# A change to a kernel

A Trainium2 kernel in Tile for eight cores. Each change is traced through the code before it is run; then its result is given, and at the end why.

## The reference

~~~python
import numpy as np
import jax
import jax.numpy as jnp
def _softmax(x, axis=-1):
    return jax.nn.softmax(x, axis=axis)
def _gelu(x):
    return jax.nn.gelu(x, approximate=True)
def _silu(x):
    return jax.nn.silu(x)
def _sigmoid(x):
    return jax.nn.sigmoid(x)
def _layernorm(x, axis=-1, eps=1e-05):
    m = jnp.mean(x, axis=axis, keepdims=True)
    v = jnp.var(x, axis=axis, keepdims=True)
    return (x - m) / jnp.sqrt(v + eps)
def _scatter_add(tgt, idx, src, axis=0):
    return tgt.at[idx].add(src)
def _segment_sum(src, seg, n):
    return jax.ops.segment_sum(src, seg, n)
kernel_name = 'mk_cond_resid_d1_seqx_r8_198ce9'
def setup_float32(seed: int=0):
    np.random.seed(seed)
    _w = jnp.asarray
    def _rec_inputs():
        import jax
        import jax.numpy as jnp
        _rk = jax.random.key(0)
        x = 7.22e-05 + 1 * jax.random.normal(jax.random.fold_in(_rk, 1), (32, 128, 128), jnp.float32)
        _lenS = 128 - jax.random.randint(jax.random.fold_in(_rk, 7), (32,), 0, max(1, 128 // 4) + 1, jnp.int32)
        _lenS2 = 128 - jax.random.randint(jax.random.fold_in(_rk, 8), (32,), 0, max(1, 128 // 4) + 1, jnp.int32)
        cond_8 = -0.104238 + 1.01173 * jax.random.normal(jax.random.fold_in(_rk, 11), (32, 8), jnp.float32)
        return (x, cond_8)
    x, cond_8 = _rec_inputs()
    def _L0_cond_setup():
        import jax, jax.numpy as jnp
        import numpy as np
        TOP_K = 2
        NUM_MOE_LAYERS = 12
        def _gemma_mlp(x, gate_w, up_w, down_w):
            g = jnp.einsum('bsh,hi->bsi', x, gate_w)
            u = jnp.einsum('bsh,hi->bsi', x, up_w)
            return jnp.einsum('bsi,ih->bsh', jax.nn.gelu(g, approximate=True) * u, down_w)
        key = jax.random.key(0)
        ks = jax.random.split(key, 8)
        B, S, H, I, E = (32, 32, 128, 512, 8)
        std = 0.02
        return {'x': jax.random.normal(ks[0], (B, S, H), jnp.float32), 'router_logits': jax.random.normal(ks[1], (B, E), jnp.float32), 'skill_gate': jax.random.normal(ks[2], (E, H, I), jnp.float32) * std, 'skill_up': jax.random.normal(ks[3], (E, H, I), jnp.float32) * std, 'skill_down': jax.random.normal(ks[4], (E, I, H), jnp.float32) * std, 'shared_gate': jax.random.normal(ks[5], (H, I), jnp.float32) * std, 'shared_up': jax.random.normal(ks[6], (H, I), jnp.float32) * std, 'shared_down': jax.random.normal(ks[7], (I, H), jnp.float32) * std}
    _L0_cond_all = _L0_cond_setup()
    _L0_cond_in = {k: v for k, v in _L0_cond_all.items() if k in ('skill_gate', 'skill_up', 'skill_down', 'shared_gate', 'shared_up', 'shared_down')}
    del _L0_cond_all
    return {'x': x, 'cond_8': cond_8, 'L0_cond_skill_gate': _L0_cond_in['skill_gate'], 'L0_cond_skill_up': _L0_cond_in['skill_up'], 'L0_cond_skill_down': _L0_cond_in['skill_down'], 'L0_cond_shared_gate': _L0_cond_in['shared_gate'], 'L0_cond_shared_up': _L0_cond_in['shared_up'], 'L0_cond_shared_down': _L0_cond_in['shared_down']}
def reference_float32(x, cond_8, L0_cond_skill_gate, L0_cond_skill_up, L0_cond_skill_down, L0_cond_shared_gate, L0_cond_shared_up, L0_cond_shared_down):
    import jax
    import jax.numpy as jnp
    def _L0_cond_ref(x, router_logits, skill_gate, skill_up, skill_down, shared_gate, shared_up, shared_down):
        import jax, jax.numpy as jnp
        import numpy as np
        TOP_K = 2
        NUM_MOE_LAYERS = 12
        def _gemma_mlp(x, gate_w, up_w, down_w):
            g = jnp.einsum('bsh,hi->bsi', x, gate_w)
            u = jnp.einsum('bsh,hi->bsi', x, up_w)
            return jnp.einsum('bsi,ih->bsh', jax.nn.gelu(g, approximate=True) * u, down_w)
        B = x.shape[0]
        E = skill_gate.shape[0]
        rw = jax.nn.softmax(router_logits.astype(jnp.float32), axis=-1)
        w, sel = jax.lax.top_k(rw, TOP_K)
        w = w / w.sum(axis=-1, keepdims=True)
        w = w.astype(x.dtype)
        scale = 1.0 / NUM_MOE_LAYERS
        w = scale * w + (1.0 - scale) * jax.lax.stop_gradient(w)
        dense_w = jnp.zeros((B, E), x.dtype).at[jnp.arange(B)[:, None], sel].add(w)
        def step(acc, params):
            g, u, d, we = params
            return (acc + we[:, None, None] * _gemma_mlp(x, g, u, d), None)
        out, _ = jax.lax.scan(step, jnp.zeros_like(x), (skill_gate, skill_up, skill_down, dense_w.T))
        out = out + _gemma_mlp(x, shared_gate, shared_up, shared_down)
        return out
    x = x + _L0_cond_ref(x, cond_8, L0_cond_skill_gate, L0_cond_skill_up, L0_cond_skill_down, L0_cond_shared_gate, L0_cond_shared_up, L0_cond_shared_down)
    return x
_drawn_inputs = setup_float32
def setup_float32(seed=0):
    import zlib
    import numpy as np
    out = dict(_drawn_inputs(seed))
    spreads = {}
    factors = {'cond_8': 7.115,
     'L0_cond_skill_gate': 6.409,
     'L0_cond_skill_up': 6.323,
     'L0_cond_skill_down': 6.326,
     'L0_cond_shared_gate': 4.734,
     'L0_cond_shared_up': 4.652,
     'L0_cond_shared_down': 4.649}
    for name, (base, spread) in spreads.items():
        noise = np.random.default_rng([zlib.crc32(name.encode()), seed]).standard_normal(out[name].shape)
        drawn = base * np.exp(spread * noise) if base else spread * noise
        out[name] = jnp.asarray(drawn.astype(out[name].dtype))
    for name, factor in factors.items():
        out[name] = (out[name] * factor).astype(out[name].dtype)
    return out
def setup_inputs():
    return {k: jnp.asarray(v).astype(jnp.bfloat16) for k, v in setup_float32(0).items()}
def reference(**inputs):
    out = reference_float32(**{k: v.astype(jnp.float32) for k, v in inputs.items()})
    return jax.tree.map(lambda v: v.astype(jnp.bfloat16), out)
~~~

## The kernel

This version passes the check below.

~~~python
from concourse import mybir, bass
from concourse.libnrt import PhysicalAddress, logical_to_physical_core_id
from concourse.kernels.custom_comms.operand import get_peer_info
from concourse.masks import make_identity
PAIR = ("core_a", "core_b")
E = mybir.EngineType
BF = mybir.dt.bfloat16
F32 = mybir.dt.float32
I32 = mybir.dt.int32
U32 = mybir.dt.uint32
ACTF = mybir.ActivationFunctionType
ALU = mybir.AluOpType
def input_shard_spec():
    return {
        "x": (PAIR, None, None),
        "cond_8": (PAIR, None),
        "L0_cond_skill_gate": (None, None, "hbm"),
        "L0_cond_skill_up": (None, None, "hbm"),
        "L0_cond_skill_down": (None, "hbm", None),
        "L0_cond_shared_gate": (None, "hbm"),
        "L0_cond_shared_up": (None, "hbm"),
        "L0_cond_shared_down": ("hbm", None),
    }
def _address(arm, rank):
    base = arm.logical - arm.logical % 8
    return PhysicalAddress.from_phys(
        logical_to_physical_core_id(base + rank, arm.node_id_4), arm.node_id_4
    )
def _route(arm, rank):
    p = get_peer_info(arm.pa, _address(arm, rank))
    return dict(pid=p.peer_pid, routing_id=p.peer_routing_id, dma_engine_mask=p.peer_dma_mask)
def _engines(src_pa, dst_pa):
    return get_peer_info(src_pa, dst_pa).peer_dma_mask.bit_count()
def kernel(tc, ins, outs):
    nc = tc.nc
    out = outs[0]
    x, cond = ins["x"], ins["cond_8"]
    with (
        tc.sbuf_pool(name="sb", bufs=1) as pool,
        tc.sbuf_pool(name="act", bufs=6) as apool,
        tc.psum_pool(name="psg", bufs=2) as gpool,
        tc.psum_pool(name="psu", bufs=3) as upool,
        tc.psum_pool(name="acc", bufs=1) as cpool,
    ):
        xn = pool.tile([128, 1024], BF, name="xn")
        ident = pool.tile([128, 128], BF, name="ident")
        cb = pool.tile([8, 8], BF, name="cb")
        sg = pool.tile([128, 256], BF, name="sg")
        su = pool.tile([128, 256], BF, name="su")
        sd = pool.tile([128, 2, 128], BF, name="sd")
        wgu = pool.tile([128, 2, 8 * 256], BF, name="wgu")
        wd = pool.tile([128, 8 * 256], BF, name="wd")
        sgu = {b: pool.tile([128, 2, 256], BF, name=f"sgu{b}") for b in range(1, 8)}
        sdn = {b: pool.tile([128, 256], BF, name=f"sdn{b}") for b in range(8)}
        xT = pool.tile([128, 2, 512], BF, name="xT")
        xw = pool.tile([128, 2, 2, 512], BF, name="xw")
        mx = pool.tile([8, 8], BF, name="mx")
        mi = pool.tile([8, 8], U32, name="mi")
        place = pool.tile([8, 12], BF, name="place")
        vals = pool.tile([8, 4], BF, name="vals")
        spread = pool.tile([8, 4, 12], BF, name="spread")
        ones = pool.tile([8, 128], BF, name="ones")
        dd = pool.tile([128, 8], F32, name="dd")
        th = pool.tile([128, 8], F32, name="th")
        wts = pool.tile([128, 16], F32, name="wts")
        offs = pool.tile([128, 16], I32, name="offs")
        junk = pool.tile([128, 512], BF, name="junk")
        jact = pool.tile([128, 1], F32, name="jact")
        part = [pool.tile([128, 128], BF, name=f"part{i}") for i in range(4)]
        recv = [pool.tile([128, 128], BF, name=f"recv{i}") for i in range(4)]
        ys = [pool.tile([128, 128], BF, name=f"y{i}") for i in range(4)]
        gat = [pool.tile([64, 8, 2, 128], BF, name=f"gat{i}") for i in range(4)]
        nc.sync.dma_start(
            out=xn[:].rearrange("p (g f) -> p g f", g=2),
            in_=x.rearrange("b s h -> (b s h)").rearrange("(g p f) -> p g f", g=2, p=128),
        )
        nc.sync.dma_start(out=cb[:], in_=cond[:, :])
        nc.sync.dma_start(out=sg[:], in_=ins["L0_cond_shared_gate"][:, :])
        nc.sync.dma_start(out=su[:], in_=ins["L0_cond_shared_up"][:, :])
        Wv = wgu[:].rearrange("p g (e f) -> p g e f", e=8)
        for e in (slice(0, 2), slice(2, 4), slice(4, 6), slice(6, 8)):
            nc.sync.dma_start(out=Wv[:, 0, e], in_=ins["L0_cond_skill_gate"][e].rearrange("e h i -> h e i"))
        nc.sync.dma_start(
            out=sd[:], in_=ins["L0_cond_shared_down"].rearrange("(p c) h -> p c h", c=2)
        )
        nc.sync.dma_start(out=Wv[:, 1], in_=ins["L0_cond_skill_up"].rearrange("e h i -> h e i"))
        nc.sync.dma_start(
            out=wd[:].rearrange("p (e f) -> p e f", e=8),
            in_=ins["L0_cond_skill_down"].rearrange("e (p c) h -> p e (c h)", c=2),
        )
        nc.vector.memset(junk[:], 0.0)
        make_identity(nc, ident[:])
        nc.scalar.activation(jact[:], junk[:, 0:1], ACTF.Gelu_apprx_tanh)
        own_p = nc.tensor.partition_id() & 1
        accP = cpool.tile([128, 512], F32, name="accP")
        accO = [cpool.tile([128, 256], F32, name=f"accO{i}") for i in range(2)]
        def own_acc(i):
            return (accP, 0) if i == 3 else (accO[i % 2], i // 2 * 128)
        with tc.collective(
            replica_groups=[list(range(8))],
            shared_outs=[t[:] for t in recv + gat],
            sems=8,
        ) as cc, tc.manual_schedule(engines={E.PE, E.DVE, E.Activation, E.Pool}):
            jp = gpool.tile([128, 512], F32, name="g")
            for _ in range(5):
                nc.tensor.matmul(jp[:, 0:512], lhsT=junk[:, 0:128], rhs=junk[:], start=True, stop=True)
            xps = [upool.tile([128, 512], F32, name="u"), accP]
            for s in range(2):
                xv = xps[s][:].rearrange("h (b o p e) -> h e o b p", b=4, o=2, e=2)
                g = 1 - own_p if s == 0 else own_p
                for j in range(4):
                    nc.tensor.matmul(
                        xv[:, j // 2, j % 2], lhsT=xn[:, bass.ds(g * 512 + j * 128, 128)], rhs=ident[:],
                        start=True, stop=True,
                    )
            nc.vector.memset(ones[:], 1.0)
            nc.vector.tensor_copy(place[:, 0:8], ident[0:8, 0:8])
            nc.vector.tensor_copy(place[:, 8:12], ident[0:8, 0:4])
            nc.vector.max(out=mx[:], in_=cb[:])
            nc.vector.max_index(out=mi[:], in_max=mx[:], in_values=cb[:])
            nc.vector.tensor_copy(vals[:, 2:4], mx[:, 0:2])
            nc.vector.tensor_scalar(vals[:, 0:2], mi[:, 0:2], 256, None, op0=ALU.mult)
            nc.vector.tensor_tensor(
                out=spread[:], in0=place[:].unsqueeze(1).to_broadcast([8, 4, 12]),
                in1=vals[:].unsqueeze(2).to_broadcast([8, 4, 12]), op=ALU.mult,
            )
            routes = accO[0]
            nc.tensor.matmul(
                routes[:, 0:32].rearrange("p (v b) -> p v b", v=4), lhsT=ones[:],
                rhs=spread[:, :, bass.ds((1 - own_p) * 4, 8)], start=True, stop=True,
            )
            for i in range(2):
                nc.scalar.copy(xT[:, 0, i * 256:(i + 1) * 256], xps[0][:, i * 256:(i + 1) * 256])
            nc.vector.tensor_copy(offs[:], routes[:, 0:16])
            nc.vector.tensor_copy(dd[:], routes[:, 16:24])
            nc.vector.tensor_tensor(out=dd[:], in0=dd[:], in1=routes[:, 24:32], op=ALU.subtract)
            nc.vector.tensor_copy(xT[:, 1, 0:256], xps[1][:, 0:256])
            def scale_x(s, ks):
                for k in ks:
                    nc.gpsimd.tensor_tensor(
                        out=xw[:, s, k, :].rearrange("h (b t) -> h b t", b=4),
                        in0=xT[:, s, :].rearrange("h (b t) -> h b t", b=4),
                        in1=wts[:, k * 8 + s * 4:k * 8 + (s + 1) * 4].unsqueeze(2).to_broadcast([128, 4, 128]),
                        op=ALU.mult,
                    )
            def offsets(engine, first, end):
                _, vals = nc.values_load_multi_w_load_instructions(
                    offs[0:1, first:end], engines=[engine], min_val=0, max_val=7 * 256,
                    skip_runtime_bounds_check_because="an index that max_index finds among 8 columns, times 256",
                )
                return list(vals)
            off_v, off_g, off_a, off_p = {}, {}, {}, {}
            by_act, by_dve, by_pool = (nc.scalar.copy, off_a), (nc.vector.tensor_copy, off_v), (nc.gpsimd.tensor_copy, off_g)
            def fetch_gu(b, by):
                copy, off = by
                copy(sgu[b][:], wgu[:, :, bass.ds(off[b], 256)])
            def fetch_part(b, by, which):
                copy, off = by
                copy(sgu[b][:, which], wgu[:, which, bass.ds(off[b], 256)])
            def fetch_down(b, by):
                copy, off = by
                copy(sdn[b][:], wd[:, bass.ds(off[b], 256)])
            def gate_up(b, k, which, c):
                if k == 0 or b == 0:
                    return wgu[:, which, c:][:, bass.ds(off_p[b, k], 128, 2)]
                return sgu[b][:, which, c:256:2]
            def down_w(b, k, c):
                if k == 0 or b == 1:
                    return wd[:, c * 128:][:, bass.ds(off_p[b, k], 128)]
                return sdn[b][:, c * 128:(c + 1) * 128]
            started = set()
            def down(bank, lo, n, lhsT, rhs, stop=False):
                nc.tensor.matmul(
                    bank[:, lo:lo + n], lhsT=lhsT, rhs=rhs, start=bank.name not in started, stop=stop,
                    skip_group_check=True,
                )
                started.add(bank.name)
            units = [("s", 0, 0, 0, 256), ("s", 0, 0, 256, 256), ("s", 0, 1, 0, 512)]
            units += [("s", 1, c, 0, 512) for c in range(2)]
            ALL = ((0, 0), (1, 0), (0, 1), (1, 1))
            units += [("r", s, b, ALL) for s, b in ((0, 0), (0, 1), (0, 2), (1, 0), (0, 3), (1, 1))]
            units += [("r", 1, 2, ((k, 0), (k, 1))) for k in range(2)]
            units += [("r", 1, 3, ((k, 0), (k, 1))) for k in range(2)]
            hs = {}
            def weigh():
                nc.scalar.activation(th[:], dd[:], ACTF.Tanh, scale=0.5)
                nc.vector.tensor_scalar(wts[:, 0:8], th[:], 0.5, 0.5, op0=ALU.mult, op1=ALU.add)
                nc.vector.tensor_scalar(wts[:, 8:16], th[:], -0.5, 0.5, op0=ALU.mult, op1=ALU.add)
            acts = {}
            def products(u, which, dst, fill):
                kind, s, i = u[:3]
                if kind == "s":
                    t0, width = u[3:]
                    nc.tensor.matmul(
                        dst[:, 0:width], lhsT=(sg, su)[which][:, i:256:2], rhs=xT[:, s, t0:t0 + width],
                        start=True, stop=True,
                    )
                    return width
                t = slice(i * 128, (i + 1) * 128)
                for q, (k, c) in enumerate(u[3]):
                    nc.tensor.matmul(
                        dst[:, q * 128:(q + 1) * 128], lhsT=gate_up(s * 4 + i, k, which, c),
                        rhs=xw[:, s, k, t] if which else xT[:, s, t], start=True, stop=True,
                    )
                    if fill:
                        for each in fill.pop(0):
                            each()
                return 128 * len(u[3])
            def gate_stage(u, fill):
                gp = gpool.tile([128, 512], F32, name="g")
                width = products(u, 0, gp, fill)
                a = apool.tile([128, 512], BF, name="a")
                nc.scalar.activation(a[:, 0:width], gp[:, 0:width], ACTF.Gelu_apprx_tanh)
                acts[u] = a
            def mult_stage(u, fill):
                up = upool.tile([128, 512], F32, name="u")
                width = products(u, 1, up, fill)
                h = apool.tile([128, 512], BF, name="h")
                nc.vector.tensor_tensor(
                    out=h[:, 0:width], in0=up[:, 0:width], in1=acts.pop(u)[:, 0:width], op=ALU.mult
                )
                hs[u] = h
            def up_stage(u, fill=(), between=()):
                fill = list(fill)
                gate_stage(u, fill)
                for each in between:
                    each()
                mult_stage(u, fill)
            def shared_down(u, tokens=range(4)):
                _, s, i, t0, width = u
                h = hs[u]
                for q in range(width // 128):
                    if t0 // 128 + q in tokens:
                        bank, lo = (accP, t0 + q * 128) if s == 0 else own_acc(q)
                        yield lambda bank=bank, lo=lo, q=q: down(bank, lo, 128, h[:, q * 128:(q + 1) * 128], sd[:, i, :])
            def down_stage(u):
                kind, s, i = u[:3]
                if kind == "s":
                    for each in shared_down(u):
                        each()
                    return
                h = hs.pop(u)
                b = s * 4 + i
                bank, lo = (accP, i * 128) if s == 0 else own_acc(i)
                order = list(enumerate(u[3]))
                if s == 0:
                    order.sort(key=lambda each: each[1])
                for q, (k, c) in order:
                    last = k == 1 and c == 1 and (s == 0 and i == 3 or s == 1 and i > 0)
                    down(bank, lo, 128, h[:, q * 128:(q + 1) * 128], down_w(b, k, c), stop=last)
                if s == 0:
                    nc.scalar.copy(part[i][:], bank[:, lo:lo + 128])
            def add_shared(i):
                started.discard(accP.name)
                for u in S[3:]:
                    for each in shared_down(u, (i,)):
                        each()
            def add_residual(i):
                bank, lo = own_acc(i)
                down(bank, lo, 128, xT[:, 1, i * 128:(i + 1) * 128], ident[:])
            def add_recv(i):
                bank, lo = own_acc(i)
                down(bank, lo, 128, ident[:], recv[i][:])
            def pull(i, copy):
                bank, lo = own_acc(i)
                copy(ys[i][:], bank[:, lo:lo + 128])
            def pull_sum(i):
                bank, lo = own_acc(i)
                nc.vector.tensor_tensor(out=ys[i][:], in0=bank[:, lo:lo + 128], in1=recv[i][:], op=ALU.add)
            def home(arm, i):
                r = arm.logical % 8
                for o in range(2):
                    cc.remote_dma(
                        gat[i][:, r, o, :], ys[i][o * 64:(o + 1) * 64, :], remote_sem=cc.sems[4 + i], **_route(arm, 0)
                    )
            def to_peer(arm, p):
                to = _route(arm, arm.logical % 8 ^ 1)
                cc.remote_dma(recv[p][:], part[p][:], remote_sem=cc.sems[p], **to)
                return to["dma_engine_mask"].bit_count()
            act, dve = nc.scalar.copy, nc.vector.tensor_copy
            S, R, O, H = units[:5], units[5:11], units[11:13], units[13:]
            up_stage(S[0], between=[weigh])
            up_stage(S[1])
            nc.scalar.copy(xT[:, 1, 256:512], xps[1][:, 256:512])
            scale_x(0, (0, 1))
            scale_x(1, (0, 1))
            off_g.update(zip(range(2, 8), offsets(E.Pool, 10, 16)))
            for j, v in enumerate(offsets(E.PE, 0, 10)):
                off_p[j % 8, j // 8] = v
            up_stage(S[2])
            off_v.update(zip(range(2, 5), offsets(E.DVE, 10, 13)))
            off_a.update(zip(range(2), offsets(E.Activation, 8, 10)))
            down_stage(S[0])
            up_stage(S[3])
            up_stage(S[4])
            fetch_gu(2, by_dve)
            fetch_gu(5, by_pool)
            fetch_down(2, by_pool)
            fetch_gu(6, by_pool)
            for each in shared_down(S[1]):
                each()
            fetch_part(1, by_act, 0)
            add_residual(0)
            up_stage(R[0], fill=[
                (lambda: add_residual(1),), (lambda: add_residual(2),), *((each,) for each in shared_down(S[2])),
            ])
            fetch_part(1, by_act, 1)
            fetch_gu(4, by_dve)
            up_stage(R[1], fill=[
                (), *((each,) for each in shared_down(S[3], range(3))), (),
                *((each,) for each in shared_down(S[4], range(3))),
            ])
            fetch_gu(3, by_dve)
            fetch_down(0, by_act)
            up_stage(R[2])
            down_stage(R[0])
            up_stage(R[3])
            down_stage(R[1])
            for arm in tc.SwitchCoreId([E.Pool], n=128):
                for p in range(2):
                    k = to_peer(arm, p)
            for p in range(4):
                cc.wait_inc(cc.sems[p], k, acquire=[recv[p][:]])
            fetch_down(4, by_pool)
            fetch_gu(7, by_pool)
            fetch_down(3, by_pool)
            for b in range(5, 8):
                fetch_down(b, by_pool)
            up_stage(R[4])
            up_stage(R[5])
            down_stage(R[2])
            add_recv(0)
            down_stage(R[3])
            pull(0, act)
            up_stage(O[0])
            up_stage(O[1])
            down_stage(R[4])
            gate_stage(H[0], [])
            down_stage(R[5])
            pull_sum(1)
            gate_stage(H[1], [])
            mult_stage(H[0], [])
            mult_stage(H[1], [])
            add_recv(2)
            down_stage(O[0])
            down_stage(O[1])
            pull(2, act)
            add_shared(3)
            add_residual(3)
            down_stage(H[0])
            add_recv(3)
            down_stage(H[1])
            pull(3, act)
            outv = out.rearrange("(r b) (p o) h -> b p r (o h)", b=4, o=2)
            for arm in tc.SwitchCoreId([E.Pool, E.SP], n=128):
                to_peer(arm, 2)
                home(arm, 0)
                to_peer(arm, 3)
                for b in range(1, 4):
                    home(arm, b)
                if arm.logical % 8 == 0:
                    total = 2 * sum(_engines(_address(arm, q), arm.pa) for q in range(8))
                    for b in range(4):
                        cc.wait_inc(cc.sems[4 + b], total, acquire=[gat[b][:]])
                        nc.sync.dma_start(out=outv[b], in_=gat[b][:].rearrange("p r o h -> p r (o h)"))
~~~

## The check

Each version is built for the chip and then run in the instruction-level simulator with its race detector on. The run must end, and the outputs must be finite and agree with the reference within bounds. A version can fail by a data race, a semaphore race, a deadlock, NaN or inf, wrong values, a read of memory that it has not written, or a refusal by the build. The simulator fills memory that was never written with NaN and refuses most reads of bytes that still belong to an earlier tile. Tile gives a tile its slot at its first write; tiles of one tag take their slots in the order in which the code first writes them, while other ready work may be reordered; a deadlock over slots is found when the kernel is built. The race detector takes semaphore waits and drains, with what follows from them, as order. Queue order serves between TensorE's matmuls and transposes, except in the row-tile case below; on another engine it does not order a compute instruction's write after an earlier compute instruction's read, whatever the distance. It also counts as data races, when nothing orders them, two engines on one PSUM bank and 32-partition quadrant, reads included; two matmuls from different row tiles of one tiling mode into one bank and quadrant; and two Pool instructions in which different Q7 cores both read or both write the same 16 partitions, the cores being counted from each operand's start partition. A wait on an engine's compute instruction covers its earlier compute instructions. Most reads of SBUF or PSUM bytes last written under another tensor's name are refused, padding included.

## Change 1, to the kernel above

~~~diff
--- before.py
+++ after.py
@@ -178,7 +178,8 @@
             units = [("s", 0, 0, 0, 256), ("s", 0, 0, 256, 256), ("s", 0, 1, 0, 512)]
             units += [("s", 1, c, 0, 512) for c in range(2)]
             ALL = ((0, 0), (1, 0), (0, 1), (1, 1))
-            units += [("r", s, b, ALL) for s, b in ((0, 0), (0, 1), (0, 2), (1, 0), (0, 3), (1, 1))]
+            units += [("r", 0, 0, ALL), ("r", 0, 1, ((0, 0), (0, 1), (1, 0), (1, 1)))]
+            units += [("r", s, b, ALL) for s, b in ((0, 2), (1, 0), (0, 3), (1, 1))]
             units += [("r", 1, 2, ((k, 0), (k, 1))) for k in range(2)]
             units += [("r", 1, 3, ((k, 0), (k, 1))) for k in range(2)]
             hs = {}
@@ -306,10 +307,8 @@
             ])
             fetch_part(1, by_act, 1)
             fetch_gu(4, by_dve)
-            up_stage(R[1], fill=[
-                (), *((each,) for each in shared_down(S[3], range(3))), (),
-                *((each,) for each in shared_down(S[4], range(3))),
-            ])
+            late = [each for each in shared_down(S[4], range(3))]
+            up_stage(R[1], fill=[*((each,) for each in shared_down(S[3], range(3))), (), (), late])
             fetch_gu(3, by_dve)
             fetch_down(0, by_act)
             up_stage(R[2])
~~~

### Trace

1. The diff, in order.
 - Hunk 1: `units` entry for ("r", 0, 1) gets its own pair order ((0,0),(0,1),(1,0),(1,1)) in place of `ALL`. It touches the column order inside tags "g", "a", "u" and "h" for R[1], and reads of `wgu`, `sgu[1]`, `xT`, `xw`, `wd`, `sdn`.
 - Hunk 2: the `fill` of R[1] becomes three S[3] products, two empty entries and a list `late` with three S[4] products. It touches PE order and the banks accO0 and accO1. No semaphore, tag or shape is altered.

2. Slicing. `units` holds 5 "s" entries, then 2 + 4 = 6 "r" entries, then 2, then 2. So `units[5:11]` still gives R = (0,0),(0,1),(0,2),(1,0),(0,3),(1,1), and O and H are unmoved. Each entry is a tuple, so it still serves as a key in `acts` and `hs`, and all keys are distinct.

3. Do the columns of R[1] agree across gate, up and down? `products` runs `for q, (k, c) in enumerate(u[3])`: q0=(0,0), q1=(0,1), q2=(1,0), q3=(1,1). Gate and up use the same u[3], so the multiply pairs column q with column q. In `down_stage`, `order.sort(key=lambda each: each[1])` leaves q as 0,1,2,3, and each h slice meets `down_w(1, k, c)` of its own pair. Earlier the sort gave q 0,2,1,3, which is the same (k,c) sequence, so even the accumulation order into accP at column 128 is unchanged. `last` needs i == 3 when s == 0, so it is False here as before.

4. Operand sources for b=1. For k=0, `gate_up` takes `off_p[1, 0]` from j=1. For k=1 it takes `sgu[1][:, which, c:256:2]`. Plane 0 is written by `fetch_part(1, by_act, 0)` before R[0], and plane 1 by `fetch_part(1, by_act, 1)` before R[1]. First reads of each plane now fall at q2 instead of q1, hence later than the writes in the code. `down_w` with b == 1 uses `off_p[1, 0]` and `off_p[1, 1]`, j=1 and j=9, both loaded by `offsets(E.PE, 0, 10)`. The moving operand `xw[:, 0, k, 128:256]` was written by `scale_x(0, (0, 1))`.

5. Are all six shared products issued, each once? The new list has 3 + 2 + 1 = 6 entries, and R[1] has 8 products. Gate q0, q1, q2 pop S[3] tokens 0, 1, 2; gate q3 pops (); up q0 pops (); up q1 pops `late` and runs its three callables. At up q2 and q3 `if fill:` is false. Old list: 8 entries for 8 products. Nothing is lost or doubled. `up_stage` copies the list once and passes the same object to both stages, so pops carry over.

6. Could `late` bind wrong values, being collected before use? The lambda fixes `bank`, `lo` and `q` as defaults; `h`, `i` and `sd` come from the single generator frame, where h = hs[S[4]] and i = 1 do not change. hs[S[4]] was set by `up_stage(S[4])`. `shared_down` does not pop hs, so `add_shared(3)` still finds it. The binding holds.

7. PSUM bits. Tokens 0, 1, 2 go to (accO0,0), (accO1,0), (accO0,128). `add_residual(0)` opened accO0 with start, and R[0]'s fill ran `add_residual(1)` (start on accO1) and `add_residual(2)` (no start, bits clear there, so overwrite). All precede R[1]. The six products therefore add with start False. The Trainium skill's PSUM page says a matmul without first_mm adds where the bit is set, and that matmul writes land in issue order; S[3] and S[4] remain in their former sequence per token.

8. Can another engine be in accO0 or accO1 then? The readers of `routes` in accO0 are the early DVE copies and the DVE subtract, which precede `add_residual(0)`; the next readers are `pull(0)` and `pull_sum(1)`, far later. Three back-to-back matmuls into those banks are all K=128 and one row tile, so no tiling clash.

9. Could the earlier PE position form a cycle over slots? S[3] token 0 now runs one matmul sooner, and `late` sits before up q2. They need only h of S[3] and S[4], produced by DVE multiplies placed before R[0]'s. R[1]'s own h comes after. First writes per tag keep their order, and the h tiles of S[3] and S[4] keep their last readers in `add_shared(3)`. No wait points backwards.

10. Weighing: the riskiest new access is `late`, three accumulations into accO0 and accO1 between up q1 and up q2; the residual matmuls issued before R[1] and the untouched S[4] tile close it. Column pairing closes by the shared u[3]. No fault was found, and the forecast is a pass.

Verdict before the run: it passes the check (chance of passing: 96 in 100).

### Result

The version passed the check.

## Why change 1 passed

A near version gave wrong values:

~~~text
AssertionError: relative error 2.339812e-01 > 2e-2
assert 0.23398122364513407 < 0.02
~~~

From that version to this one:

~~~diff
--- before.py
+++ after.py
@@ -310,10 +310,4 @@
             late = [each for each in shared_down(S[4], range(3))]
             up_stage(R[1], fill=[*((each,) for each in shared_down(S[3], range(3))), (), (), late])
-            fetch_part(1, by_act, 1)
-            fetch_gu(4, by_dve)
-            up_stage(R[1], fill=[
-                (), *((each,) for each in shared_down(S[3], range(3))), (),
-                *((each,) for each in shared_down(S[4], range(3))),
-            ])
             fetch_gu(3, by_dve)
             fetch_down(0, by_act)
~~~

It could most easily have broken on the count of side matmuls that ride in R[1]. `down` adds into a bank that is already in `started` where the bit is set, as it is for tokens 0 to 2 after the residual matmuls, so each shared product of S[3] and S[4] for tokens 0 to 2 must be issued exactly once. One line keeps that: `fill=[*((each,) for each in shared_down(S[3], range(3))), (), (), late]`. It has six entries for eight products and carries three S[3] and three S[4] callables, six in all. Each entry is popped once, because `up_stage` makes one list and passes it to both stages.

The near version keeps that call and also the old `up_stage(R[1], fill=[...])`, which builds fresh generators for the same six products. Twelve matmuls then go into accO0 and accO1, and the second six add, since `start` is False and the bits there are set. The repeated fetches rewrite plane 1 of `sgu[1]` and all of `sgu[4]` with the same values, the repeated gate and up only replace `hs[R[1]]` by a tile of the same values, and `down_stage(R[1])` runs once. The doubled term is this core's shared-expert part for own tokens 0 to 2; token 3 is added later by `add_shared(3)`. That fits finite output with `relative error 2.339812e-01 > 2e-2`. The message names no buffer, but the deleted lines are the only difference. The rule comes from the code, with the Trainium skill's PSUM page: a matmul without first_mm adds where the bit is set.

The trace in hindsight. The forecast was right. Step 5 decided it: six products, each popped once, none doubled; the near version breaks exactly that count. Steps 3 and 7 carry the rest, with column pairing through the shared u[3] and accumulation with start False after the residual matmuls. Two details are false, and neither bears on the verdict. Step 1 lists `sdn` among the reads of R[1], but b is 1 there, so `down_w` always reads `wd`, as step 4 says. Step 6 places `sd` in the generator frame, but it is a variable of `kernel`; it does not change either. The pass settles the slot question of step 9 and the bank question of step 8 for this build and simulator; a run on a chip is not run.

To carry over. When side matmuls that accumulate are moved between fill lists, count how often each is issued over all the calls that remain, because a list left behind adds its products a second time without any race.
